# A change to a kernel

A Trainium2 kernel in raw Bass. Each change is traced through the code before it is run; then its result is given, and at the end why.

## The inputs

From the reference program:

~~~python
kernel_name = 'mk_flamingo_gated_d1_seqx_r4_1289a8'
~~~

The reference program's inputs, by name, type and shape:

~~~text
x: float32 [32, 128, 256]
ctx_1024: float32 [32, 128, 256]
g_xattn: float32 [1]
g_ffn: float32 [1]
L0_xattn_w: float32 [1, 1, 256]
L0_xattn_u: float32 [1, 1, 256]
L0_ffn_clip_x: float32 [1]
L0_ffn_clip_down: float32 [1]
L0_ffn_w_gate: float32 [704, 256]
L0_ffn_w_up: float32 [704, 256]
L0_ffn_w_down: float32 [256, 704]
~~~

## The kernel

This version passes the check below. Parts that the changes do not touch are left out, as marked.

~~~python
from contextlib import ExitStack
import concourse.bass as bass
from concourse import mybir
ALU = mybir.AluOpType
ACT = mybir.ActivationFunctionType
AX = mybir.AxisListType
F32 = mybir.dt.float32
BF16 = mybir.dt.bfloat16
I8 = mybir.dt.int8
P = 128
QMAX = 127.0
EPS = 1e-5
def wait(engine, semaphore, value):
    if isinstance(value, int) and value <= 0:
        return
    engine.wait_ge(semaphore, value)
def gated_rwkv_ffn(nc, x, ctx_kv, g_xattn, g_ffn, w, u, clip_x, clip_down, w_gate, w_up, w_down, out):
    SEQS, T, C = x.shape
    I = w_gate.shape[0]
    CH = C // P
    GS = 4
    GROUPS = SEQS // GS
    UNIT = GS * T
    GC = GS * C
    TOK = SEQS * T
    KI = I // P
    IR = I - KI * P
    KA = KI + 1
    BT = 1024
    BLOCKS = TOK // BT
    HB = KI * BT + BT // 2
    BS = BT // T
    SCW = UNIT + 2
    assert T == P and IR == P // 2 and UNIT == 512 and CH == 2 and GROUPS >= 5
    with ExitStack() as stack:
        def sb(name, shape, dt=F32):
            return stack.enter_context(nc.sbuf_tensor(name, shape, dt))
        def sem(name):
# ... lines 39 to 45 stand in the diff
        w_scale = sb("w_scale", [P, 2, KA])
        ident = sb("ident", [P, P])
        ident_b = sb("ident_b", [P, P], BF16)
        ones = sb("ones", [P, P])
        small = sb("small", [P, 64])
        peaks = sb("peaks", [P, GROUPS])
# ... lines 52 to 57 stand in the diff
            at[0] += cols
            assert at[0] <= BLOCKS * HB
            return hidden[:, at[0] - cols:at[0]]
        ctx_all = part(SEQS * C)
        ek = part(2 * UNIT).rearrange("p (s n) -> p s n", s=2)
        pk = part(2 * UNIT).rearrange("p (s n) -> p s n", s=2)
# ... lines 64 to 68 left out
        lnd = part(UNIT)
        rden = part(2 * UNIT).rearrange("p (s n) -> p s n", s=2)
        late = silu_out[:, :, :].rearrange("p s n -> p (s n)")
        mixed = late[:, 0:2 * UNIT].rearrange("p (s n) -> p s n", s=2)
        z = late[:, 2 * UNIT:2 * UNIT + GC]
        z_flat = z_t[:, :, :].rearrange("p h n -> p (h n)")
# ... lines 75 to 88 stand in the diff
        wu_raw = small[:, 16:20]
        e_wu = small[:, 20:24]
        down_scale = small[:, 24:26]
        down_inv = small[:, 26:28]
        top_row = small[:, 28:29]
        w_inv = sb("w_inv", [P, 2, KA])
        down_diag = sb("down_diag", [P, CH, P])
        peak_diag = sb("peak_diag", [P, P])
        mix_scale = sb("mix_scale", [P, 2, KA])
        bn1 = sb("bn1", [P, GS, 6])
        mv1 = sb("mv1", [P, GS, 2])
        ve1 = sb("ve1", [P, GS])
        rs1 = sb("rs1", [P, GS])
        nr1 = sb("nr1", [P, GS])
        mr1 = sb("mr1", [P, GS])
        bn2 = sb("bn2", [P, GS, 6])
        mv2 = sb("mv2", [P, GS, 2])
        ve2 = sb("ve2", [P, GS])
        rs2 = sb("rs2", [P, GS])
        consts = sb("consts", [P, 3, GS])
        zero_tile = sb("zero_tile", [P, 2, GS + 1])
        zeros = zero_tile[:, :, :]
        s = {n: sem(n) for n in (
            "w_in", "small_in", "ctx_in", "x_in", "ones_set", "ident_set", "mask_set", "tanh_done", "ewu_done",
            "decay_set", "w_peak", "w_rec", "w_quant", "w_cast", "w_turned", "w_stored", "prep",
            "ek_done", "pk_done", "ekT", "pkT", "cur_e", "cur_p", "scan_e", "scan_p", "zero_e", "zero_p",
            "sum_e", "sum_p", "den_done", "ln_done", "rden_done", "mixed_done", "x1_done",
# ... lines 116 to 122 stand in the diff
        x_v = x.rearrange("b t c -> t b c")
        ctx_v = ctx_kv.rearrange("b t c -> t b c")
# ... lines 125 to 137 stand in the diff
        @block.sync
        def _(sp):
            for name, src in (("g_x", g_xattn), ("g_f", g_ffn), ("clx", clip_x), ("cld", clip_down)):
                sp.dma_start(S[name], src.rearrange("(a b) -> a b", a=1).broadcast_to([P, 1])).then_inc(s["small_in"], 16)
            with nc.allow_non_contiguous_dma("256 values, once"):
                sp.dma_start(wu_raw[:, 0:2], w.rearrange("a b (h c) -> c (a b h)", h=CH)).then_inc(s["small_in"], 16)
                sp.dma_start(wu_raw[:, 2:4], u.rearrange("a b (h c) -> c (a b h)", h=CH)).then_inc(s["small_in"], 16)
            def load(g):
                sp.dma_start(seqs(ctx_all, g * GS, GS), ctx_v[:, bass.ds(g * GS, GS), :]).then_inc(s["ctx_in"], 16)
                sp.dma_start(seqs(x_all, g * GS, GS), x_v[:, bass.ds(g * GS, GS), :]).then_inc(s["x_in"], 16)
            load(0)
            with sp.Fori(1, GROUPS) as g:
# ... lines 150 to 153 left out
            for m, src in ((0, w_gate), (1, w_up)):
                rows = w_nat[:, m, :].rearrange("p (k c) -> p k c", c=C)
                sp.dma_start(rows[:, 0:KI, :], src[0:KI * P, :].rearrange("(k p) c -> p k c", p=P)).then_inc(s["w_in"], 16)
                for half in range(2):
                    sp.dma_start(rows[half * IR:(half + 1) * IR, KI, :], src[KI * P:I, :]).then_inc(s["w_in"], 16)
            down = w_nat[:, 2, :].rearrange("p (h i) -> p h i", h=CH)
            sp.dma_start(down[:, :, 0:I], w_down.rearrange("(h p) i -> p h i", p=P)).then_inc(s["w_in"], 16)
            sp.dma_start(down[:, :, I:KA * P],
                         w_down.rearrange("(h p) i -> p h i", p=P)[:, :, KI * P:I]).then_inc(s["w_in"], 16)
            with sp.Fori(0, BLOCKS) as b:
                for half in range(4):
                    sp.wait_ge(s["sum_done"], 4 * b + half + 1)
                    sp.dma_start(out_v[:, bass.ds(b * BS + 2 * half, 2), :],
                                 seqs(x_all, b * BS + 2 * half, 2)).then_inc(s["out_done"], 16)
            sp.wait_ge(s["out_done"], 16 * 4 * BLOCKS)
        @block.gpsimd
        def _(pool):
            nc.gpsimd.memset(ones[:, :], 1.0).then_inc(s["ones_set"], 1)
# ... lines 172 to 175 left out
            nc.gpsimd.affine_select(out=ident[:, :], in_=ones[:, :], compare_op=ALU.is_equal, fill=0.0, base=0,
                                    pattern=[[-1, P]], channel_multiplier=1).then_inc(s["ident_set"], 1)
            pool.wait_ge(s["ident_set"], 1)
            nc.gpsimd.tensor_copy(ident_b[:, :], ident[:, :]).then_inc(s["ident_set"], 1)
# ... lines 180 to 183 left out
            def product(g, h):
                if not ok(g):
# ... lines 186 to 189 left out
                nc.gpsimd.tensor_tensor(pk[:, h, :].rearrange("p (b c) -> p b c", c=P),
                                        ek[:, h, :].rearrange("p (b c) -> p b c", c=P),
                                        seqs(ctx_all, g * GS, GS)[:, :, h * P:(h + 1) * P],
                                        ALU.mult).then_inc(s["pk_done"], 1)
            def zero(g, h, q, done, signal):
                if not ok(g):
# ... lines 196 to 198 left out
            def residual(g, h):
                if not ok(g):
# ... lines 201 to 207 left out
            def rstd1(g):
                if not ok(g):
                    return
                wait(pool, s["mv1_done"], g + 1)
                nc.gpsimd.tensor_scalar(ve1[:, :], mv1[:, :, 1], 1.0, EPS, ALU.mult, ALU.add).then_inc(s["ve1_done"], 1)
# ... lines 213 to 216 left out
                nc.gpsimd.tensor_tensor(nr1[:, :], rs1[:, :], consts[:, 2, :], ALU.mult)
                nc.gpsimd.tensor_tensor(mr1[:, :], rs1[:, :], mv1[:, :, 0], ALU.mult).then_inc(s["sc1_done"], 1)
            def rstd2(g):
                if not ok(g):
                    return
                wait(pool, s["mv2_done"], g + 1)
                nc.gpsimd.tensor_scalar(ve2[:, :], mv2[:, :, 1], 1.0, EPS, ALU.mult, ALU.add).then_inc(s["ve2_done"], 1)
# ... lines 224 to 230 left out
            def step(g):
                for h in range(2):
                    wait(pool, s["ctx_in"], 16 * g + 32) if ok(g + 1) and ok(g) else None
                    residual(g - 1, h)
                    zero(g, h, 0, s["scan_e"], s["zero_e"])
                    product(g + 1, h) if ok(g) else None
                    zero(g, h, 2, s["scan_p"], s["zero_p"])
# ... lines 238 to 243 stand in the diff
                    nc.gpsimd.tensor_tensor(xs, xs, ffn[:, i % 2, :], ALU.add).then_inc(s["sum_done"], 1)
        @block.scalar
        def _(act):
            act.wait_ge(s["small_in"], 96)
            nc.scalar.activation(S["tanh_x"], S["g_x"], ACT.Tanh).then_inc(s["tanh_done"], 1)
            nc.scalar.activation(S["tanh_f"], S["g_f"], ACT.Tanh).then_inc(s["tanh_done"], 1)
            nc.scalar.activation(S["sgx"], S["clx"], ACT.Exp, scale=-1.0).then_inc(s["tanh_done"], 1)
            nc.scalar.activation(S["sgd"], S["cld"], ACT.Exp, scale=-1.0).then_inc(s["tanh_done"], 1)
            nc.scalar.activation(e_wu, wu_raw, ACT.Exp).then_inc(s["ewu_done"], 1)
            def exp_k(g, h):
                if not ok(g):
# ... lines 255 to 262 left out
            def current(g, h):
                if not ok(g):
                    return
                n = 2 * g + h
                for q, ready, freed, signal in ((0, s["ekT"], s["sum_e"], s["cur_e"]),
# ... lines 268 to 270 left out
                    nc.scalar.activation(cur[:, h, q, :], ps[:, 2 * h + q, :], ACT.Copy,
                                         scale=e_wu[:, 2 + h:3 + h]).then_inc(signal, 1)
            def exp_z(g):
                if not ok(g):
# ... lines 275 to 278 left out
                for i in range(GS):
                    last = nc.scalar.activation(ez[:, i * C:(i + 1) * C], xs[:, i, :], ACT.Exp,
                                                scale=nr1[:, i:i + 1], bias=mr1[:, i:i + 1])
                last.then_inc(s["ez_done"], 1)
            def reciprocal(g, h):
                if not ok(g):
                    return
                n = 2 * g + h
                wait(act, s["den_done"], n + 1)
                wait(act, s["rden_done"], n)
                nc.scalar.activation(lnd, den[:, h, :], ACT.Ln).then_inc(s["ln_done"], 1)
                wait(act, s["ln_done"], n + 1)
                wait(act, s["mixed_done"], n - 1)
                nc.scalar.activation(rden[:, h, :], lnd, ACT.Exp, scale=-1.0).then_inc(s["rden_done"], 1)
            def keep_z(g):
                if not ok(g):
# ... lines 295 to 346 stand in the diff
            def link(ins):
                prep[0] += 1
                ins.then_inc(s["prep"], 1)
                dve.wait_ge(s["prep"], prep[0])
            dve.wait_ge(s["tanh_done"], 4)
            for n in ("sgx", "sgd"):
                link(nc.vector.tensor_scalar(S[n], S[n], 1.0, None, ALU.add))
                link(nc.vector.reciprocal(S[n], S[n]))
            dve.wait_ge(s["mask_set"], 3)
            dve.wait_ge(s["ident_set"], 2)
            dve.wait_ge(s["ewu_done"], 1)
            for h in range(CH):
                d = decay[:, h, :, :]
# ... lines 360 to 385 stand in the diff
                if not ok(g):
                    return
                wait(dve, s["x_in"], 16 * g + 16)
                wait(dve, s["mv1_done"], g)
                xs = seqs(x_all, g * GS, GS)
                for i in range(GS):
                    last = nc.vector.bn_stats(bn1[:, i, :], xs[:, i, :])
                last.then_inc(s["bn1_done"], 1)
                wait(dve, s["bn1_done"], g + 1)
                wait(dve, s["sc1_done"], g)
            def join1(g):
                if not ok(g):
                    return
                for i in range(GS):
                    last = nc.vector.bn_aggr(mv1[:, i, :], bn1[:, i, :])
                last.then_inc(s["mv1_done"], 1)
            def stats2(g):
                if not ok(g):
                    return
                wait(dve, s["x1_done"], 2 * g + 2)
                wait(dve, s["mv2_done"], g)
                xs = seqs(x_all, g * GS, GS)
                for i in range(GS):
                    last = nc.vector.bn_stats(bn2[:, i, :], xs[:, i, :])
                last.then_inc(s["bn2_done"], 1)
                wait(dve, s["bn2_done"], g + 1)
                wait(dve, s["z_done"], g)
                wait(dve, s["rs2_done"], g)
            def join2(g):
                if not ok(g):
                    return
                for i in range(GS):
                    last = nc.vector.bn_aggr(mv2[:, i, :], bn2[:, i, :])
                last.then_inc(s["mv2_done"], 1)
            def scan(g, h, q, ready, read, freed, signal):
                if not ok(g):
# ... lines 422 to 426 left out
                src = ps[:, 2 * h + q, :]
                nc.vector.tensor_tensor_scan(scans[:, h, 2 * q, 1:UNIT + 1], decay[:, h, 0, :], src, 0.0,
                                             ALU.mult, ALU.add)
                nc.vector.tensor_tensor_scan(scans[:, h, 2 * q + 1, 0:UNIT][:, ::-1], decay[:, h, 1, ::-1],
                                             src[:, ::-1], 0.0, ALU.mult, ALU.add).then_inc(signal, 1)
            def denominator(g, h):
                if not ok(g):
                    return
                n = 2 * g + h
                wait(dve, s["sum_e"], n + 1)
                wait(dve, s["ez_done"], g + 1)
                wait(dve, s["ln_done"], n - 1)
                nc.vector.scalar_tensor_tensor(den[:, h, :].rearrange("p (b c) -> p b c", c=P),
                                               ez.rearrange("p (b c) -> p b c", c=C)[:, :, h * P:(h + 1) * P], 1.0,
                                               ps[:, 4, :].rearrange("p (b c) -> p b c", c=P),
                                               ALU.add, ALU.mult).then_inc(s["den_done"], 1)
            def mix(g, h):
                if not ok(g):
                    return
                n = 2 * g + h
                wait(dve, s["sum_p"], n + 1)
                wait(dve, s["rden_done"], n + 1)
                wait(dve, s["x1_done"], n - 1)
                nc.vector.scalar_tensor_tensor(mixed[:, h, :], ps[:, 5, :], S["tanh_x"], rden[:, h, :],
                                               ALU.mult, ALU.mult).then_inc(s["mixed_done"], 1)
            def normalise(g):
                if not ok(g):
                    return
                wait(dve, s["rs2_done"], g + 1)
                wait(dve, s["zT"], g)
                wait(dve, s["peak_done"], g)
                xs = seqs(x_all, g * GS, GS)
                for i in range(GS):
                    last = nc.vector.tensor_scalar(z[:, i * C:(i + 1) * C], xs[:, i, :], mv2[:, i, 0:1],
                                                   rs2[:, i:i + 1], ALU.subtract, ALU.mult)
                last.then_inc(s["z_done"], 1)
                wait(dve, s["z_done"], g + 1)
                nc.vector.tensor_reduce(peaks[:, bass.ds(g, 1)], z, AX.X, ALU.max,
                                        apply_absolute_value=True).then_inc(s["peak_done"], 1)
# ... lines 466 to 554 stand in the diff
            def turn_in(g, h):
                if not ok(g):
                    return
                n = 2 * g + h
                for q, tile, ready, signal, cur_done, scanned in (
                        (0, ek, s["ek_done"], s["ekT"], s["cur_e"], s["scan_e"]),
# ... lines 561 to 564 left out
                    for i in range(GS):
                        last = nc.tensor.transpose(ps[:, 2 * h + q, i * T:(i + 1) * T],
                                                   tile[:, h, i * P:(i + 1) * P], ident[:, :])
                    last.then_inc(signal, 1)
            def turn_out(g, h, q, zeroed, cur_done, used, signal):
                if not ok(g):
# ... lines 571 to 575 left out
                for i in range(GS):
                    dst = ps[:, 4 + q, i * P:(i + 1) * P]
                    nc.tensor.matmul(dst, cur[:, h, q, i * T:(i + 1) * T], ident[:, :],
                                     start=True, stop=False, is_transpose=True)
                    nc.tensor.matmul(dst, scans[:, h, 2 * q, i * T:(i + 1) * T], ident[:, :],
                                     start=False, stop=False, is_transpose=True)
                    last = nc.tensor.matmul(dst, scans[:, h, 2 * q + 1, i * T + 1:(i + 1) * T + 1], ident[:, :],
                                            start=False, stop=True, is_transpose=True)
                last.then_inc(signal, 1)
# ... lines 585 to 588 left out
            def turn_z(g):
                if not ok(g):
                    return
                wait(pe, s["z_done"], g + 1)
                wait(pe, s["z_kept"], g)
                for h in range(CH):
                    for i in range(GS):
                        last = nc.tensor.transpose(ps[:, 6 + h, i * T:(i + 1) * T],
# ... lines 597 to 603 stand in the diff
                    sum_e(g, h)
# ... lines 605 to 680 stand in the diff
        'L0_ffn_w_gate', 'L0_ffn_w_up', 'L0_ffn_w_down']
def kernel(**inputs):
    import numpy as _np
    import concourse.bacc as _bacc
    from concourse import mybir as _mybir
    from concourse.bass_utils import run_bass_kernel_spmd as _run
# ... lines 687 to 696 left out
~~~

## The check

Each version is built for the chip and then run in the instruction-level simulator with its race detector on. The run must end, and the outputs must be finite and agree with the reference within bounds. A version can fail by a data race, a semaphore race, a deadlock, NaN or inf, wrong values, a read of memory that it has not written, or a refusal by the build. The simulator fills memory that was never written with NaN and refuses most reads of bytes that still belong to an earlier tile.

## Change 1, to the kernel above

~~~diff
--- before.py
+++ after.py
@@ -39,7 +39,7 @@
             return stack.enter_context(nc.semaphore(name))
         x_all = sb("x_all", [P, SEQS * C])
         z_t = sb("z_t", [P, CH, TOK])
-        xq = sb("xq", [P, 2, CH, BT], BF16)
+        xq = sb("xq", [P, 2, 2, CH, 512], BF16)
         wgT = sb("wgT", [P, CH, KA * P], BF16)
         wuT = sb("wuT", [P, CH, KA * P], BF16)
         wdT = sb("wdT", [P, KA, C], BF16)
@@ -52,6 +52,7 @@
         h_peaks = sb("h_peaks", [P, BLOCKS * KA])
         down_row = sb("down_row", [P, C])
         silu_out = sb("silu_out", [P, 2, BT])
+        up_out = sb("up_out", [P, BT])
         hidden = sb("hidden", [P, BLOCKS * HB])
         at = [0]
         def part(cols):
@@ -75,14 +76,17 @@
         W3 = 3 * KA * C
         w_nat = ctx_all[:, 0:W3].rearrange("p (m n) -> p m n", m=3)
         w_intb = ctx_all[:, W3:W3 + W3 // 2].bitcast(BF16).rearrange("p (m n) -> p m n", m=3)
+        wd_intb = sb("wd_intb", [P, KA * C], BF16)
         w_int = ctx_all[:, W3 + W3 // 2:W3 + W3 // 2 + W3 // 4].bitcast(I8).rearrange("p (m n) -> p m n", m=3)
         W_GROUPS = -(-W3 // GC)
         assert W3 + W3 // 2 + W3 // 4 <= SEQS * C
-        x8 = sb("x8", [P, CH, BT], I8)
+        x8 = sb("x8", [P, 2, CH, 512], I8)
         hq = z_flat[:, 0:HB].bitcast(BF16).rearrange("p (s n) -> p s n", s=2)
         ffn = z_flat[:, HB:HB + 2 * 512].rearrange("p (s n) -> p s n", s=2)
         h8 = sb("h8", [P, 2, HB], I8)
         ps = stack.enter_context(nc.psum_tensor("ps", [P, 8, 512], F32))
+        EVEN = (KA + 1) // 2
+        ODD = KA // 2
         names = ["g_x", "g_f", "clx", "cld", "tanh_x", "tanh_f", "sgx", "sgd", "s_x", "inv_x", "s_h", "inv_h",
                  "top", "out_scale"]
         S = {n: small[:, i:i + 1] for i, n in enumerate(names)}
@@ -116,7 +120,7 @@
             "bn1_done", "mv1_done", "ve1_done", "rs1_done", "sc1_done", "ez_done",
             "bn2_done", "mv2_done", "ve2_done", "rs2_done", "z_done", "zT", "z_kept", "peak_done",
             "top_done", "topT", "top_row_done", "diag_done", "top_all", "scale_x", "x8_done", "xq_done", "gate_up",
-            "silu_done", "h_done", "hpeak_done",
+            "silu_done", "up_kept", "h_even", "h_odd", "hpeak_done",
             "h_top", "h_topT", "h_top_row", "h_diag", "h_top_all", "scale_h", "row_done", "row_ps",
             "h8_done", "hq_done", "down_done", "ffn_done", "sum_done", "out_done")}
         block = stack.enter_context(nc.Block())
@@ -125,13 +129,13 @@
         out_v = out.rearrange("b t c -> t b c")
         def ok(g):
             return not isinstance(g, int) or 0 <= g < GROUPS
-        def iterate(engine, step, last_skew, ahead):
+        def iterate(engine, step, last_skew, ahead, stop=None):
             first, end = last_skew, GROUPS - ahead
             for g in range(first):
                 step(g)
             with engine.Fori(first, end) as g:
                 step(g)
-            for g in range(end, GROUPS + last_skew):
+            for g in range(end, stop or GROUPS + last_skew):
                 step(g)
         def seqs(tile, first, n):
             return tile[:, bass.ds(first * C, n * C)].rearrange("p (b c) -> p b c", c=C)
@@ -238,6 +242,12 @@
                     rstd2(g - 2) if h == 0 else (rstd1(g + 1) if ok(g) else None)
             iterate(pool, step, 3, 1)
             with pool.Fori(0, BLOCKS) as b:
+                for k in range(0, KA, 2):
+                    pool.wait_ge(s["silu_done"], KA * b + k + 1)
+                    pool.wait_ge(s["up_kept"], EVEN * (b + 1) + k // 2 + 1)
+                    nc.gpsimd.tensor_tensor(hidden[:, bass.ds(b * HB + k * BT, BT)], silu_out[:, 0, :], up_out[:, :],
+                                            ALU.mult).then_inc(s["h_even"], 1)
+            with pool.Fori(0, BLOCKS) as b:
                 for i in range(4):
                     pool.wait_ge(s["ffn_done"], 4 * b + i + 1)
                     xs = x_all[:, bass.ds(b * BS * C + i * 2 * C, 2 * C)]
@@ -295,52 +305,77 @@
                     return
                 wait(act, s["zT"], g + 1)
                 nc.scalar.activation(z_t[:, :, bass.ds(g * UNIT, UNIT)], ps[:, 6:8, :], ACT.Copy).then_inc(s["z_kept"], 1)
+            def quantise_weights(m):
+                act.wait_ge(s["w_rec"], m + 1)
+                cols, parts = (C, KA) if m < 2 else (KA * P, CH)
+                inverse = w_inv[:, m, :] if m < 2 else down_inv
+                for i in range(parts):
+                    last = nc.scalar.activation(w_int[:, m, i * cols:(i + 1) * cols], w_nat[:, m, i * cols:(i + 1) * cols],
+                                                ACT.Copy, scale=inverse[:, i:i + 1])
+                last.then_inc(s["w_quant"], 1)
+                act.wait_ge(s["w_quant"], m + 1)
+                nc.scalar.activation(w_intb[:, m, :] if m < 2 else wd_intb[:, :], w_int[:, m, :], ACT.Copy).then_inc(s["w_cast"], 1)
+            def keep_weights(m):
+                for h in range(CH):
+                    act.wait_ge(s["w_turned"], CH * m + h + 1)
+                    bank = ps[:, (2 * m + h) % 4, 0:KA * P // 2].bitcast(BF16)
+                    if m < 2:
+                        last = nc.scalar.activation((wgT, wuT)[m][:, h, :], bank, ACT.Copy)
+                    else:
+                        last = nc.scalar.activation(wdT[:, :, h * P:(h + 1) * P], bank.rearrange("p (k n) -> p k n", n=P),
+                                                    ACT.Copy)
+                    last.then_inc(s["w_stored"], 1)
             exp_k(0, 0)
             exp_k(0, 1)
             current(0, 0)
             def step(g):
+                if isinstance(g, int) and g == GROUPS + 1:
+                    nc.scalar.preload_act_table(ACT.Silu)
+                    for m in range(2):
+                        quantise_weights(m)
+                    for m in range(2):
+                        keep_weights(m)
+                if isinstance(g, int) and g == GROUPS + 2:
+                    quantise_weights(2)
                 for h in range(2):
                     exp_k(g + 1, h) if ok(g) else None
                     reciprocal(g - 1, 1) if h == 0 else reciprocal(g, 0)
                     current(g, 1) if h == 0 else (current(g + 1, 0) if ok(g) else None)
                     exp_z(g) if h == 0 else keep_z(g - 3)
             iterate(act, step, 3, 1)
-            for m in range(3):
-                act.wait_ge(s["w_quant"], m + 1)
-                nc.scalar.activation(w_intb[:, m, :], w_int[:, m, :], ACT.Copy).then_inc(s["w_cast"], 1)
-            for m, dst in ((0, wgT), (1, wuT)):
-                for h in range(CH):
-                    act.wait_ge(s["w_turned"], 2 * m + h + 1)
-                    nc.scalar.activation(dst[:, h, :], ps[:, 2 * m + h, 0:KA * P // 2].bitcast(BF16),
-                                         ACT.Copy).then_inc(s["w_stored"], 1)
-            for h in range(CH):
-                act.wait_ge(s["w_turned"], 5 + h)
-                nc.scalar.activation(wdT[:, :, h * P:(h + 1) * P],
-                                     ps[:, 4 + h, 0:KA * P // 2].bitcast(BF16).rearrange("p (k n) -> p k n", n=P),
-                                     ACT.Copy).then_inc(s["w_stored"], 1)
             def cast_x(b, sl):
-                act.wait_ge(s["x8_done"], b + 1)
-                wait(act, s["gate_up"], KA * (b - 1))
-                nc.scalar.activation(xq[:, sl, :, :], x8[:, :, :], ACT.Copy).then_inc(s["xq_done"], 1)
+                for j in range(2):
+                    act.wait_ge(s["x8_done"], 2 * b + j + 1)
+                    wait(act, s["gate_up"], KA * (b - 1))
+                    nc.scalar.activation(xq[:, sl, j, :, :], x8[:, j, :, :], ACT.Copy).then_inc(s["xq_done"], 1)
             cast_x(0, 0)
             for b in range(BLOCKS):
                 for k in range(KA):
                     if k == 2 and b + 1 < BLOCKS:
                         cast_x(b + 1, (b + 1) % 2)
                     cols = BT if k < KI else BT // 2
-                    n = KA * b + k
-                    act.wait_ge(s["gate_up"], n + 1)
+                    banks = [ps[:, 4 * (k % 2) + 2 * m:4 * (k % 2) + 2 * m + 2, :].rearrange("p a n -> p (a n)")[:, 0:cols]
+                             for m in range(2)]
+                    act.wait_ge(s["gate_up"], KA * b + k + 1)
+                    if b == 0 and k == 0:
+                        act.wait_ge(s["scale_x"], 1)
+                    if k % 2 == 0:
+                        wait(act, s["h_even"], EVEN * b + k // 2)
+                    else:
+                        wait(act, s["h_odd"], ODD * (b + 1) + k // 2)
+                    nc.scalar.activation(silu_out[:, k % 2, 0:cols], banks[0],
+                                         ACT.Silu, scale=mix_scale[:, 0, k:k + 1]).then_inc(s["silu_done"], 1)
+                    if k % 2 == 0:
+                        nc.scalar.activation(up_out[:, :], banks[1], ACT.Copy,
+                                             scale=mix_scale[:, 1, k:k + 1]).then_inc(s["up_kept"], 1)
+            keep_weights(2)
+            for b in range(BLOCKS):
+                for k in range(KA):
+                    act.wait_ge(s["h8_done"], KA * b + k + 1)
                     if k == 0:
-                        act.wait_ge(s["scale_x"], 1)
-                    act.wait_ge(s["h_done"], n + 1)
-                    nc.scalar.activation(silu_out[:, k % 2, 0:cols],
-                                         ps[:, 4 * (k % 2):4 * (k % 2) + 2, :].rearrange("p a n -> p (a n)")[:, 0:cols],
-                                         ACT.Silu, scale=mix_scale[:, 0, k:k + 1]).then_inc(s["silu_done"], 1)
-            with act.Fori(0, BLOCKS // 2) as bb:
-                for sl in range(2):
-                    act.wait_ge(s["h8_done"], 2 * bb + sl + 1)
-                    act.wait_ge(s["down_done"], 8 * bb + 4 * sl + 1)
-                    nc.scalar.activation(hq[:, sl, :], h8[:, sl, :], ACT.Copy).then_inc(s["hq_done"], 1)
+                        wait(act, s["down_done"], 4 * (b - 1))
+                    cols = slice(k * BT, min((k + 1) * BT, HB))
+                    nc.scalar.activation(hq[:, b % 2, cols], h8[:, b % 2, cols], ACT.Copy).then_inc(s["hq_done"], 1)
         @block.vector
         def _(dve):
             prep = [0]
@@ -360,26 +395,15 @@
                 link(nc.vector.tensor_scalar(d, d, e_wu[:, h:h + 1], None, ALU.mult))
             rows = [w_nat[:, m, :].rearrange("p (k c) -> p k c", c=C) for m in range(2)]
             down = w_nat[:, 2, :].rearrange("p (h i) -> p h i", h=CH)
-            def weight_scales():
+            def weight_scales(m):
                 dve.wait_ge(s["w_in"], 128)
-                for m in range(2):
-                    link(nc.vector.tensor_reduce(w_scale[:, m, :], rows[m], AX.X, ALU.max, apply_absolute_value=True))
-                link(nc.vector.tensor_scalar(w_scale[:, :, :], w_scale[:, :, :], 1.0 / QMAX, None, ALU.mult))
-                link(nc.vector.reciprocal(w_inv[:, :, :], w_scale[:, :, :]))
-            def quantise_gate_up():
-                for m in range(2):
-                    for k in range(KA):
-                        last = nc.vector.tensor_scalar(w_int[:, m, k * C:(k + 1) * C], rows[m][:, k, :],
-                                                       w_inv[:, m, k:k + 1], None, ALU.mult)
-                    last.then_inc(s["w_quant"], 1)
-            def quantise_down():
+                link(nc.vector.tensor_reduce(w_scale[:, m, :], rows[m], AX.X, ALU.max, apply_absolute_value=True))
+                link(nc.vector.tensor_scalar(w_scale[:, m, :], w_scale[:, m, :], 1.0 / QMAX, None, ALU.mult))
+                nc.vector.reciprocal(w_inv[:, m, :], w_scale[:, m, :]).then_inc(s["w_rec"], 1)
+            def down_scales():
                 link(nc.vector.tensor_reduce(down_scale, down, AX.X, ALU.max, apply_absolute_value=True))
                 link(nc.vector.tensor_scalar(down_scale, down_scale, 1.0 / QMAX, None, ALU.mult))
-                link(nc.vector.reciprocal(down_inv, down_scale))
-                for h in range(CH):
-                    last = nc.vector.tensor_scalar(w_int[:, 2, h * KA * P:(h + 1) * KA * P], down[:, h, :],
-                                                   down_inv[:, h:h + 1], None, ALU.mult)
-                last.then_inc(s["w_quant"], 1)
+                nc.vector.reciprocal(down_inv, down_scale).then_inc(s["w_rec"], 1)
                 for h in range(CH):
                     link(nc.vector.tensor_scalar(down_diag[:, h, :], ident[:, :], down_scale[:, h:h + 1], None, ALU.mult))
             def stats1(g):
@@ -466,89 +490,107 @@
             stats1(0)
             join1(0)
             def step(g):
-                last_steps = isinstance(g, int) and g >= GROUPS
                 for h in range(2):
                     scan(g, h, 0, s["ekT"], s["cur_e"], s["sum_e"], s["scan_e"])
                     denominator(g - 1, 1) if h == 0 else denominator(g, 0)
-                    if h == 0:
-                        stats2(g - 2)
-                    else:
-                        stats1(g + 1) if ok(g) else None
+                    stats2(g - 2) if h == 0 else (stats1(g + 1) if ok(g) else None)
                     scan(g, h, 1, s["pkT"], s["cur_p"], s["sum_p"], s["scan_p"])
-                    if last_steps and (g, h) == (GROUPS, 0):
-                        weight_scales()
-                    if last_steps and (g, h) == (GROUPS, 1):
-                        quantise_gate_up()
-                    if last_steps and (g, h) == (GROUPS + 1, 0):
-                        quantise_down()
-                    if h == 0:
-                        join2(g - 2)
-                    else:
-                        join1(g + 1) if ok(g) else None
+                    join2(g - 2) if h == 0 else (join1(g + 1) if ok(g) else None)
                     mix(g - 1, 1) if h == 0 else mix(g, 0)
                 normalise(g - 2)
-            iterate(dve, step, 3, 1)
+            iterate(dve, step, 3, 1, GROUPS)
+            last_g = GROUPS - 1
+            denominator(last_g, 1)
+            stats2(last_g - 1)
+            weight_scales(0)
+            join2(last_g - 1)
+            mix(last_g, 1)
+            weight_scales(1)
+            normalise(last_g - 1)
+            stats2(last_g)
+            join2(last_g)
+            down_scales()
+            normalise(last_g)
             def global_peak(tile, count, names_, quotient, scale, inverse):
                 done, turned, row, diag, every, ready = names_
                 nc.vector.tensor_reduce(S["top"], tile, AX.X, ALU.max, apply_absolute_value=True).then_inc(s[done], 1)
                 dve.wait_ge(s[turned], 1)
-                nc.vector.tensor_reduce(top_row[0:1, :], ps[0:1, 6, 0:P], AX.X, ALU.max).then_inc(s[row], 1)
+                nc.vector.tensor_reduce(top_row[0:1, :], ps[0:1, 4, 0:P], AX.X, ALU.max).then_inc(s[row], 1)
                 dve.wait_ge(s[every], 1)
-                link(nc.vector.tensor_scalar(scale, ps[:, 7, 0:1], quotient, 1.0 / QMAX, ALU.mult, ALU.mult))
+                link(nc.vector.tensor_scalar(scale, ps[:, 5, 0:1], quotient, 1.0 / QMAX, ALU.mult, ALU.mult))
                 link(nc.vector.reciprocal(inverse, scale))
             dve.wait_ge(s["peak_done"], GROUPS)
             global_peak(peaks[:, :], GROUPS, ("top_done", "topT", "top_row_done", None, "top_all", None),
                         S["sgx"], S["s_x"], S["inv_x"])
             nc.vector.tensor_scalar(mix_scale[:, :, :], w_scale[:, :, :], S["s_x"], None, ALU.mult).then_inc(s["scale_x"], 1)
             dve.wait_ge(s["scale_x"], 1)
-            nc.vector.sem_inc(s["h_done"], 2)
+            nc.vector.sem_inc(s["h_odd"], ODD)
             def quantise_x(b):
                 dve.wait_ge(s["z_kept"], GROUPS)
-                nc.vector.tensor_scalar(x8[:, :, :], z_t[:, :, bass.ds(b * BT, BT)], S["inv_x"], None,
-                                        ALU.mult).then_inc(s["x8_done"], 1)
+                for j in range(2):
+                    nc.vector.tensor_scalar(x8[:, j, :, :], z_t[:, :, bass.ds(b * BT + j * 512, 512)], S["inv_x"], None,
+                                            ALU.mult).then_inc(s["x8_done"], 1)
             quantise_x(0)
-            def hidden_block(b, more):
-                for k in range(KA):
-                    cols = BT if k < KI else BT // 2
-                    n = KA * b + k
-                    tile = hidden[:, bass.ds(b * HB + k * BT, cols)]
-                    dve.wait_ge(s["silu_done"], n + 1)
-                    nc.vector.scalar_tensor_tensor(
-                        tile, ps[:, 4 * (k % 2) + 2:4 * (k % 2) + 4, :].rearrange("p a n -> p (a n)")[:, 0:cols],
-                        mix_scale[:, 1, k:k + 1], silu_out[:, k % 2, 0:cols], ALU.mult, ALU.mult).then_inc(s["h_done"], 1)
-                    if k == 1 and more:
-                        dve.wait_ge(s["xq_done"], b + 1)
-                        quantise_x(b + 1)
-                    dve.wait_ge(s["h_done"], n + 3)
-                    nc.vector.tensor_reduce(h_peaks[:, bass.ds(n, 1)], tile, AX.X, ALU.max,
-                                            apply_absolute_value=True).then_inc(s["hpeak_done"], 1)
-            with dve.Fori(0, BLOCKS - 1) as b:
-                hidden_block(b, True)
-            hidden_block(BLOCKS - 1, False)
+            def multiply(b, k):
+                cols = BT if k < KI else BT // 2
+                dve.wait_ge(s["silu_done"], KA * b + k + 1)
+                nc.vector.scalar_tensor_tensor(
+                    hidden[:, bass.ds(b * HB + k * BT, cols)],
+                    ps[:, 6:8, :].rearrange("p a n -> p (a n)")[:, 0:cols],
+                    mix_scale[:, 1, k:k + 1], silu_out[:, 1, 0:cols], ALU.mult, ALU.mult).then_inc(s["h_odd"], 1)
+            def peak(b, k):
+                cols = BT if k < KI else BT // 2
+                if k % 2:
+                    dve.wait_ge(s["h_odd"], ODD * (b + 1) + k // 2 + 1)
+                else:
+                    dve.wait_ge(s["h_even"], EVEN * b + k // 2 + 1)
+                nc.vector.tensor_reduce(h_peaks[:, bass.ds(KA * b + k, 1)], hidden[:, bass.ds(b * HB + k * BT, cols)],
+                                        AX.X, ALU.max, apply_absolute_value=True).then_inc(s["hpeak_done"], 1)
+            def hidden_block(b, first, last):
+                if not last:
+                    dve.wait_ge(s["xq_done"], 2 * b + 2)
+                    quantise_x(b + 1)
+                multiply(b, 1)
+                if not first:
+                    peak(b - 1, 4)
+                peak(b, 1)
+                peak(b, 0)
+                multiply(b, 3)
+                peak(b, 3)
+                multiply(b, 5)
+                peak(b, 2)
+                peak(b, 5)
+            hidden_block(0, True, False)
+            with dve.Fori(1, BLOCKS - 1) as b:
+                hidden_block(b, False, False)
+            hidden_block(BLOCKS - 1, False, True)
+            peak(BLOCKS - 1, 4)
             dve.wait_ge(s["hpeak_done"], BLOCKS * KA)
             global_peak(h_peaks[:, :], KA, ("h_top", "h_topT", "h_top_row", None, "h_top_all", None),
                         S["sgd"], S["s_h"], S["inv_h"])
             link(nc.vector.tensor_tensor(S["out_scale"], S["s_h"], S["tanh_f"], ALU.mult))
             dve.wait_ge(s["row_ps"], 1)
             link(nc.vector.tensor_scalar(down_row[:, :], ps[:, 2, 0:C], S["out_scale"], None, ALU.mult))
-            def quantise_h(b, sl):
-                nc.vector.tensor_scalar(h8[:, sl, :], hidden[:, bass.ds(b * HB, HB)], S["inv_h"], None,
-                                        ALU.mult).then_inc(s["h8_done"], 1)
-            quantise_h(0, 0)
-            def scale_out(b, sl, more):
+            def quantise_h(b, k):
+                cols = BT if k < KI else BT // 2
+                if k == 0:
+                    wait(dve, s["hq_done"], KA * (b - 1))
+                nc.vector.tensor_scalar(h8[:, b % 2, k * BT:k * BT + cols], hidden[:, b * HB + k * BT:b * HB + k * BT + cols],
+                                        S["inv_h"], None, ALU.mult).then_inc(s["h8_done"], 1)
+            for k in range(KA):
+                quantise_h(0, k)
+            for b in range(BLOCKS):
+                if b + 1 < BLOCKS:
+                    for k in range(KA):
+                        quantise_h(b + 1, k)
                 for i in range(4):
                     n = 4 * b + i
-                    if i == 1 and more:
-                        quantise_h(b + 1, 1 - sl)
-                    dve.wait_ge(s["down_done"], 4 * b + i + 6)
+                    dve.wait_ge(s["down_done"], n + 1)
                     wait(dve, s["sum_done"], n - 1)
-                    bank = ps[:, 4 + i % 4, :]
                     for j in range(2):
-                        last = nc.vector.tensor_tensor(ffn[:, i % 2, j * C:(j + 1) * C], bank[:, j * C:(j + 1) * C],
+                        last = nc.vector.tensor_tensor(ffn[:, i % 2, j * C:(j + 1) * C], ps[:, 4 + i, j * C:(j + 1) * C],
                                                        down_row[:, :], ALU.mult)
                     last.then_inc(s["ffn_done"], 1)
-            for b in range(BLOCKS):
-                scale_out(b, b % 2, b < BLOCKS - 1)
         @block.tensor
         def _(pe):
             pe.wait_ge(s["ident_set"], 2)
@@ -597,7 +639,19 @@
                                                    z[:, i * C + h * P:i * C + (h + 1) * P], ident[:, :])
                 last.then_inc(s["zT"], 1)
             turn_in(0, 0)
+            def turn_weights(m):
+                pe.wait_ge(s["w_cast"], m + 1)
+                for h in range(CH):
+                    bank = ps[:, (2 * m + h) % 4, 0:KA * P // 2].bitcast(BF16)
+                    for k in range(KA):
+                        block_ = w_intb[:, m, k * C + h * P:k * C + (h + 1) * P] if m < 2 else \
+                            wd_intb[:, (h * KA + k) * P:(h * KA + k + 1) * P]
+                        last = nc.tensor.transpose(bank[:, k * P:(k + 1) * P], block_, ident_b[:, :])
+                    last.then_inc(s["w_turned"], 1)
             def step(g):
+                if isinstance(g, int) and g == GROUPS + 2:
+                    for m in range(2):
+                        turn_weights(m)
                 for h in range(2):
                     sum_p(g - 1, 1) if h == 0 else sum_p(g, 0)
                     turn_in(g, 1) if h == 0 else (turn_in(g + 1, 0) if ok(g) else None)
@@ -605,76 +659,63 @@
                     if h == 0:
                         turn_z(g - 3)
             iterate(pe, step, 3, 1)
-            for m in range(2):
-                pe.wait_ge(s["w_cast"], m + 1)
-                for h in range(CH):
-                    bank = ps[:, 2 * m + h, 0:KA * P // 2].bitcast(BF16)
-                    for k in range(KA):
-                        last = nc.tensor.transpose(bank[:, k * P:(k + 1) * P],
-                                                   w_intb[:, m, k * C + h * P:k * C + (h + 1) * P], ident_b[:, :])
-                    last.then_inc(s["w_turned"], 1)
-            pe.wait_ge(s["w_cast"], 3)
-            for h in range(CH):
-                bank = ps[:, 4 + h, 0:KA * P // 2].bitcast(BF16)
-                for k in range(KA):
-                    last = nc.tensor.transpose(bank[:, k * P:(k + 1) * P],
-                                               w_intb[:, 2, (h * KA + k) * P:(h * KA + k + 1) * P], ident_b[:, :])
-                last.then_inc(s["w_turned"], 1)
             def every_partition(done, turned, row, every):
                 pe.wait_ge(s[done], 1)
-                nc.tensor.transpose(ps[0:1, 6, 0:P], S["top"], ident[:, :]).then_inc(s[turned], 1)
+                nc.tensor.transpose(ps[0:1, 4, 0:P], S["top"], ident[:, :]).then_inc(s[turned], 1)
                 pe.wait_ge(s[row], 1)
-                nc.tensor.matmul(ps[:, 7, 0:1], ones[0:1, :], top_row[0:1, :], start=True, stop=True).then_inc(s[every], 1)
-            pe.wait_ge(s["z_kept"], GROUPS)
+                nc.tensor.matmul(ps[:, 5, 0:1], ones[0:1, :], top_row[0:1, :], start=True, stop=True).then_inc(s[every], 1)
             every_partition("top_done", "topT", "top_row_done", "top_all")
             pe.wait_ge(s["scale_x"], 1)
-            pe.wait_ge(s["w_stored"], 6)
+            pe.wait_ge(s["w_stored"], 4)
+            pe.wait_ge(s["z_kept"], GROUPS)
+            pe.sem_inc(s["up_kept"], EVEN)
             def gate_up(b, sl):
-                pe.wait_ge(s["xq_done"], b + 1)
                 for k in range(KA):
-                    n = KA * b + k
-                    pe.wait_ge(s["h_done"], n + 1)
+                    if k % 2 == 0:
+                        pe.wait_ge(s["up_kept"], EVEN * (b + 1) + k // 2)
+                    else:
+                        pe.wait_ge(s["h_odd"], ODD * (b + 1) + k // 2)
                     for m, wT in ((0, wgT), (1, wuT)):
-                        if k < KI:
+                        for j in range(2):
+                            if k == 0 and m == 0:
+                                pe.wait_ge(s["xq_done"], 2 * b + j + 1)
                             for h in range(CH):
-                                for j in range(2):
-                                    last = nc.tensor.matmul(ps[:, 4 * (k % 2) + 2 * m + j, :],
-                                                            wT[:, h, k * P:(k + 1) * P],
-                                                            xq[:, sl, h, j * 512:(j + 1) * 512],
-                                                            start=(h == 0), stop=(h == CH - 1))
-                        else:
-                            for j in range(2):
-                                for h in range(CH):
-                                    last = nc.tensor.matmul(ps[j * IR:(j + 1) * IR, 4 * (k % 2) + 2 * m, :],
-                                                            wT[:, h, k * P:k * P + IR],
-                                                            xq[:, sl, h, j * 512:(j + 1) * 512],
-                                                            start=(h == 0), stop=(h == CH - 1))
+                                dst = ps[:, 4 * (k % 2) + 2 * m + j, :] if k < KI else \
+                                    ps[j * IR:(j + 1) * IR, 4 * (k % 2) + 2 * m, :]
+                                rows_ = P if k < KI else IR
+                                last = nc.tensor.matmul(dst, wT[:, h, k * P:k * P + rows_], xq[:, sl, j, h, :],
+                                                        start=(h == 0), stop=(h == CH - 1))
                     last.then_inc(s["gate_up"], 1)
             with pe.Fori(0, BLOCKS, 2) as b:
                 for sl in range(2):
                     gate_up(b + sl, sl)
-            pe.wait_ge(s["h_done"], KA * BLOCKS + 2)
+            pe.wait_ge(s["up_kept"], EVEN * (BLOCKS + 1))
+            turn_weights(2)
+            pe.wait_ge(s["h_odd"], ODD * (BLOCKS + 1))
             every_partition("h_top", "h_topT", "h_top_row", "h_top_all")
             for h in range(CH):
                 last = nc.tensor.matmul(ps[:, 2, h * P:(h + 1) * P], ones[:, :], down_diag[:, h, :], start=True, stop=True)
             last.then_inc(s["row_ps"], 1)
-            pe.sem_inc(s["down_done"], 5)
             def down(b, sl):
-                pe.wait_ge(s["hq_done"], b + 1)
-                for i in range(4):
-                    wait(pe, s["ffn_done"], 4 * b + i - 3)
-                    for j in range(2):
-                        t = 2 * i + j
-                        for k in range(KI):
-                            nc.tensor.matmul(ps[:, 4 + i, j * C:(j + 1) * C],
-                                             hq[:, sl, k * BT + t * P:k * BT + (t + 1) * P], wdT[:, k, :],
-                                             start=(k == 0), stop=False)
-                        lo = t * P >= BT // 2
-                        col = KI * BT + t * P - (BT // 2 if lo else 0)
-                        rows_ = slice(IR, P) if lo else slice(0, IR)
-                        last = nc.tensor.matmul(ps[:, 4 + i, j * C:(j + 1) * C], hq[rows_, sl, col:col + P],
-                                                wdT[rows_, KI, :], start=False, stop=True)
-                    last.then_inc(s["down_done"], 1)
+                for k in range(KA):
+                    pe.wait_ge(s["hq_done"], KA * b + k + 1)
+                    for i in range(4):
+                        if k == 0:
+                            wait(pe, s["ffn_done"], 4 * b + i - 3)
+                        for j in range(2):
+                            t = 2 * i + j
+                            if k < KI:
+                                lhs, rhs = hq[:, sl, k * BT + t * P:k * BT + (t + 1) * P], wdT[:, k, :]
+                            else:
+                                rows_ = slice(IR, P) if t * P >= BT // 2 else slice(0, IR)
+                                col = KI * BT + t * P % (BT // 2)
+                                lhs, rhs = hq[rows_, sl, col:col + P], wdT[rows_, KI, :]
+                            last = nc.tensor.matmul(ps[:, 4 + i, j * C:(j + 1) * C], lhs, rhs,
+                                                    start=(k == 0 and j == 0), stop=(k == KA - 1),
+                                                    skip_group_check=True)
+                        if k == KA - 1:
+                            last.then_inc(s["down_done"], 1)
+            pe.wait_ge(s["w_stored"], 6)
             for b in range(BLOCKS):
                 down(b, b % 2)
 _INS = ['x', 'ctx_1024', 'g_xattn', 'g_ffn', 'L0_xattn_w', 'L0_xattn_u', 'L0_ffn_clip_x', 'L0_ffn_clip_down',
~~~

### Trace

1. Hunks in order.
- `xq` becomes [P,2,2,CH,512] and `x8` [P,2,CH,512], both the same size as before. `up_out` (4 KiB) and `wd_intb` (3 KiB) are new.
- Semaphore `h_done` gives way to `up_kept`, `h_even` and `h_odd`; `iterate` gains `stop`.
- Pool gains a loop multiplying even k into `hidden`.
- ACT takes over weight quantisation, placed with the casts and the gate and up stores in steps GROUPS+1 and GROUPS+2. It also gets an even-k up copy and finer `hq` casts.
- DVE unrolls its tail, splits the weight scales, handles only odd products, and quantises h per k.
- PE moves the weight transposes to banks 0-3, the peak helpers to banks 4/5, and runs the down projection k-outer.

2. Sizes. `peak` names k up to 5 and `IR == P // 2`, so KA=6, KI=5, HB=5632, EVEN=ODD=3. W3=4608 and the assert needs 8064 <= SEQS*256, so SEQS=32 is the smallest multiple of 8. Then GROUPS=8 and BLOCKS=4 (64 sequences could not fit beside `hidden`). SBUF bytes: x_all and z_t 65536, xq 8192, three weight tiles 9216, silu_out 8192, up_out 4096, hidden 90112, wd_intb 3072, x8 2048, h8 11264, down_row, down_diag and the other small tiles about 4800. Total about 206.5 kB against about 212,800 bytes, more than 5 KiB of room. It fits.

3. Does the DVE tail keep the work? `iterate(dve, step, 3, 1, GROUPS)` runs 0-2, Fori 3-6, then 7. The old steps 8 and 9 held denominator(7,1), stats2(6), join2(6), mix(7,1), normalise(6), stats2(7), join2(7), normalise(7). All appear, in that order.

4. Can the drain deadlock? ACT step 9 waits `w_rec` 1 and 2. DVE gives these before normalise(6), needing only `w_in` 128 (8 DMAs) and mix(7,1), whose `rden_done` 16 comes from ACT step 8. ACT `keep_weights(0)` then waits for PE step 10. PE reaches it after turn_z(6), which needs `z_done` 7 (DVE, not blocked on ACT) and `z_kept` 6 (ACT step 8). PE's transposes need `w_cast` 1 and 2, issued before `keep_weights`. PE turn_z(7) needs `z_kept` 7, from keep_z(6) at the end of ACT step 9. No cycle. ACT step 10 waits `w_rec` 3, which follows join2(7); that too is free of ACT.

5. Does ACT's quantisation overwrite live ctx? `w_int` covers columns 6912-8063, groups 6 and 7. Pool's product of group 7 reads them. ACT's current(7,1) in step 7 waits on the transposed pk, so the product is finished (PE's wait on pk_done stands in left-out lines). `w_intb` covers groups 4 and 5, older still. Is `w_quant` waited before the int8 reread? Yes: `act.wait_ge(s["w_quant"], m + 1)`. The preload of Silu at step 9 comes after the last Exp/Ln, reciprocal(7,1) in step 8; only Copy follows.

6. Banks for the weights. m=0 uses 0,1; m=1 uses 2,3. Previous readers are the DVE scans and ACT currents of group 7, both ahead of `w_rec`/`w_cast`. ACT reads one bank while PE writes another. m=2 goes to 0,1 after `up_kept` >= 15, that is 3+4*3, so the k=4 copies of block 3 are done. Its source `wd_intb` lies outside `hidden`, so the late read sees intact bytes.

7. Peak helpers in banks 4 and 5. `top_done` follows mix(7,1) and denominator(7,1), the last readers there. ACT may still read 6:8, a different bank pair. PE waits `z_kept` 8 before gate_up reaches banks 6 and 7.

8. Gate/up counts. PE sets `up_kept` to 3. Even k waits 3(b+1)+k/2: b=0 gives 3,4,5; b=1 k=0 gives 6, after block 0's k=4 copy. ACT issues silu before the copy, so banks 0-3 are all read. Odd k waits `h_odd` 3,4,5, then 6 after multiply(0,5). The last odd waits in b=3 are 12,13,14. `h_odd` implies the silu read of 4,5 and the DVE read of 6,7.
Is the two-engine semaphore `up_kept` racy? ACT's first increment waits `gate_up` 1, which PE issues after its own `sem_inc`. Pool's first wait, 4, needs both. Each wait has one way to be met.

9. silu slots. Slot 0 and `up_out`: ACT even k waits `h_even` 3b+k/2, pool's previous product. Slot 1: ACT odd waits `h_odd` 3(b+1)+k//2. Pool waits `silu_done` 6b+k+1 and `up_kept` 3(b+1)+k/2+1, and all its operands are SBUF. Slot 0 overlays `mixed` and slot 1 `z`; both are dead once `scale_x` is set and gate_up has run.

10. x path. hidden_block(b) waits `xq_done` 2b+2 before rewriting x8: 2 at b=0 from cast_x(0,0), 4 at b=1 from ACT block 0 at k=2. That cast needs x8_done 4, produced at the head of hidden_block(0). ACT reaches k=2 needing only `h_even` and `h_odd` from earlier k; multiply(0,1) follows. Slots of xq are freed by `gate_up` 6(b-1). Progress holds.

11. Peaks. In each block k=1,0,3,2,5 are reduced, and k=4 of the previous block; the final peak(3,4) makes 24. Waits match: `h_odd` 3(b+1)+k//2+1, `h_even` 3b+k//2+1. So every `hidden` column is ordered before quantise_h. Do early block writes hit weight data? Block 0 covers w_nat and part of w_intb; PE's transposes of w_intb and ACT's quantisation precede gate_up.

12. Down path. quantise_h(b) waits `hq_done` 6(b-1), so slot b-2 has been read. ACT waits `down_done` 4(b-1), so PE has finished b-2. DVE at b=2 quantises block 3 needing hq_done 12, and ACT's block 1 needs no down_done. No cycle. PE k=0 waits `ffn_done` 4b+i-3, the last reader of bank 4+i.

13. Interleaved groups in one bank are the sharp place. `start=(k == 0 and j == 0)`: the Trainium skill's PSUM page says a first matmul clears the bits of the whole bank and quadrants written. j=0 clears, then j=1 at k=0 finds clear bits and overwrites disjoint columns; k>=1 accumulates. Each output is 128 partitions. At k=5 the two j of one i share a row half, and the halves write different banks. `t*P % (BT//2)` parses as (t*P)%512, correct.

14. Gate k=5: j selects partitions 0-63 or 64-127 of banks 4 and 6, h accumulates inside, and starts touch separate quadrants. ACT int8 output from fp32 with a [P,1] scale replaces a DVE one; the Trainium skill does not say how either rounds, and FP32 compute is common to both. That remains a small doubt.

15. Weighing: every new buffer, bank and count closes. The riskiest new access is the split start flag in `down`, closed by `start=(k == 0 and j == 0)`; next is `up_kept` with two incrementers, closed by the `gate_up` wait. The forecast is a pass.

Verdict before the run: it passes the check (chance of passing: 85 in 100).

### Result

The version passed the check.

## Why change 1 passed

A near version deadlocked:

~~~text
DeadlockException: Deadlock detected!
simulate(): machine quiescent with 17 timeline(s) still parked — deadlock:
  core 0 I-1424: parked on SemWait { wait: SyncWait { sync_type: semaphore, id: 144, ant_name: Some("z_done"), wait_mode: sem_ge_imm, wait_value: Some(7), wait_reg: None }, receive_overhead_ns: 11 }
  core 0 I-2255: parked on SemWait { wait: SyncWait { sync_type: semaphore, id: 144, ant_name: Some("z_done"), wait_mode: sem_ge_imm, wait_value: Some(7), wait_reg: None }, receive_overhead_ns: 12 }
[cut]
~~~

From that version to this one:

~~~diff
--- before.py
+++ after.py
@@ -77,4 +77,5 @@
         w_nat = ctx_all[:, 0:W3].rearrange("p (m n) -> p m n", m=3)
         w_intb = ctx_all[:, W3:W3 + W3 // 2].bitcast(BF16).rearrange("p (m n) -> p m n", m=3)
+        wd_intb = sb("wd_intb", [P, KA * C], BF16)
         w_int = ctx_all[:, W3 + W3 // 2:W3 + W3 // 2 + W3 // 4].bitcast(I8).rearrange("p (m n) -> p m n", m=3)
         W_GROUPS = -(-W3 // GC)
@@ -314,5 +315,5 @@
                 last.then_inc(s["w_quant"], 1)
                 act.wait_ge(s["w_quant"], m + 1)
-                nc.scalar.activation(w_intb[:, m, :], w_int[:, m, :], ACT.Copy).then_inc(s["w_cast"], 1)
+                nc.scalar.activation(w_intb[:, m, :] if m < 2 else wd_intb[:, :], w_int[:, m, :], ACT.Copy).then_inc(s["w_cast"], 1)
             def keep_weights(m):
                 for h in range(CH):
@@ -506,6 +507,6 @@
             mix(last_g, 1)
             weight_scales(1)
+            normalise(last_g - 1)
             stats2(last_g)
-            normalise(last_g - 1)
             join2(last_g)
             down_scales()
@@ -644,6 +645,7 @@
                     bank = ps[:, (2 * m + h) % 4, 0:KA * P // 2].bitcast(BF16)
                     for k in range(KA):
-                        at_ = k * C + h * P if m < 2 else (h * KA + k) * P
-                        last = nc.tensor.transpose(bank[:, k * P:(k + 1) * P], w_intb[:, m, at_:at_ + P], ident_b[:, :])
+                        block_ = w_intb[:, m, k * C + h * P:k * C + (h + 1) * P] if m < 2 else \
+                            wd_intb[:, (h * KA + k) * P:(h * KA + k + 1) * P]
+                        last = nc.tensor.transpose(bank[:, k * P:(k + 1) * P], block_, ident_b[:, :])
                     last.then_inc(s["w_turned"], 1)
             def step(g):
~~~

The tail is easiest to break at DVE's unrolled order. `stats2` has among the waits at its end `wait(dve, s["z_done"], g)`, so `stats2(last_g)` with last_g = 7 waits for `z_done` 7. Only `normalise(last_g - 1)`, the seventh normalise, on the same in-order engine, brings the count there. This version issues `normalise(last_g - 1)` before `stats2(last_g)`, so the increment precedes the wait.

The near version had the two the other way round: DVE would park on its own later increment. Its message shows two instructions, I-1424 and I-2255, parked on `z_done` with wait_value 7. They are likely DVE's wait in `stats2(last_g)` and PE's `turn_z(6)`, which waits `z_done` g + 1 = 7. The rule comes from the code: a wait whose only increment sits later in the same engine's stream is never met.

The other differing lines give the down weights their own `wd_intb`. In the near version they lay in `w_intb[:, 2]`, columns 6144 to 6911 of `hidden`. Block 1 writes columns 5632 to 11263 before the late `turn_weights(2)`. That overwrite would follow the deadlock; not run.

On a chip. No chip run of this version is shown, and a pass in the simulator leaves that open.

The trace in hindsight. The forecast was right. Step 3 decided it by recovering the order, but it never quoted `wait(dve, s["z_done"], g)` in `stats2`, so the self-wait was not tested.

Step 4 is false at "needing only `w_in` 128 (8 DMAs) and mix(7,1)": `denominator(last_g, 1)` and `stats2(last_g - 1)` also come first. "DVE, not blocked on ACT" and "that too is free of ACT" are false: mix(7,1), ahead of both, waits `rden_done` 16 from ACT, met in ACT step 8, so no cycle results.

Step 5's "`w_intb` covers groups 4 and 5" holds for the part this version writes: only m < 2 goes there, columns 4608 to 6143. The declared view runs on to column 6911, in group 6.

Step 10 is false at "needing only `h_even` and `h_odd` from earlier k": before k=2 ACT also waits for `gate_up`, and in block 0 for `scale_x`. PE and DVE supply these without that cast, so progress still holds.

Step 2's SEQS is inferred, and step 5's `pk_done` wait is left out. The pass settles step 14's rounding doubt in the simulator only.

To carry over. When a pipelined loop's tail is unrolled by hand on one engine, list each helper's waits, including those at its end, and check that any count made by that same engine is incremented earlier in its stream.
